# A change to a kernel

A Trainium2 kernel in raw Bass. Each change is traced through the code before it is run; then its result is given, and at the end why.

## The inputs

From the reference program:

~~~python
kernel_name = 'mk_conv_preact_d2_conv_nchw384_r2_e15f68'
~~~

The reference program's inputs, by name, type and shape:

~~~text
x: float32 [16, 192, 32, 32]
L0_conv_in_proj_w: float32 [844, 192]
L0_conv_conv_w: float32 [448, 1, 3, 3]
L0_conv_conv_b: float32 [448]
L0_conv_dt_bias: float32 [12]
L0_conv_A_log: float32 [12]
L0_conv_D: float32 [12]
L0_conv_norm_w: float32 [384]
L0_conv_norm_b: float32 [384]
L0_conv_out_proj_w: float32 [192, 384]
L1_conv_W_proj: float32 [416, 192]
L1_conv_b_proj: float32 [416]
L1_conv_A_log: float32 [192, 16]
L1_conv_D: float32 [192]
L1_conv_dt_bias: float32 [192]
L1_conv_W_out: float32 [192, 192]
L1_conv_b_out: float32 [192]
~~~

## The kernel

This version passes the check below. Parts that the changes do not touch are left out, as marked.

~~~python
from contextlib import ExitStack
import concourse.bass as bass
from concourse import mybir
ALU = mybir.AluOpType
ACT = mybir.ActivationFunctionType
F32 = mybir.dt.float32
BF16 = mybir.dt.bfloat16
AX_X = mybir.AxisListType.X
P = 128
B, C, H, W = 16, 192, 32, 32
L = H * W
Q = 128
NCH = L // Q
CB_ = C - P
GROUP = 6
GEPS = 1e-5
LEPS = 1e-5
DI = 384
NS = 32
NH = 12
HD = 32
XM = DI // P
CONVD = DI + 2 * NS
PROJ0 = 2 * DI + 2 * NS + NH
ZD = DI + NH
HPB = 4
NRB = NH // HPB
MASKED = -1e30
S1 = 16
PROJ1 = 2 * C + 2 * S1
BLK = 32
SG = P // BLK
NG = S1 // SG
NB = C // BLK
WB = P // BLK
HALF = L // 2
# ... lines 37 to 43 stand in the diff
CONV_ORDER = (0, 3, 1, 2)
CONV_AT = (3, 5, 7, 10)
IM_AT = (2, 3, 4, 7)
IM_FILLS = (2, 6, 4, 9)
CONV_BANKS = ((6, 7), (4, 5), (6, 7), (4, 5))
BC_CONV = 1
PW = W + 1
TAPW = 6
IML = (H + 2) * PW + 1
IMB = (H // 2 + 2) * PW + 1
STAGE = IML + 2
BSTAGE = IMB + 2
SSD_AT = 13
SSD_LAST = 9
PRE_AT = SSD_AT + 2 * (NCH - 1) + SSD_LAST
P1_AT = (4, 4, 5, 7, 7, 8, 9, 10)
EARLY_AT = 41
END_AT = (38, 10)
END_STEPS = 4
COL_DB, COL_D, COL_BC = C, 2 * P, 2 * C
WCOLS = 2 * C + 2 * S1
PIECE = (0, 2)
MID = 1
P1_TILES = (("dA", 0), ("BC", 0), ("xA", 0), ("xdB", 0), ("xdB", 1), ("dA", 1), ("xA", 1), ("BC", 1))
K_BC, K_XA, K_MID, K_D2, K_X2 = 2, 3, 5, 6, 7
K_ALL = len(P1_TILES)
BC_STORE_AT, MID_STORE_AT, LAST_STORE_AT = 5, 6, 8
OUT_AT = 19
SLOTS_DU, DRING, WRING, HRING, CRING = 4, 3, 2, 3, 6
LEAD = 3
BATCH = 2
BATCHES = UNITS // BATCH
HALF_BATCHES = HU // BATCH
WIDE = NG * WB
WIDE_BATCHES = WIDE // BATCH
def unit(i):
    p = i % HU
    if p < WIDE:
        return p // WB, p % WB
    return (p - WIDE) // (NB - WB), WB + (p - WIDE) % (NB - WB)
def last_of_group(i0, g):
# ... lines 85 to 94 stand in the diff
FIRST_USE = [min(i for i in range(UNITS) if block_load(i) == j) for j in range(LOADS)]
LAST_USE = [max(i for i in range(UNITS) if block_load(i) == j) for j in range(LOADS)]
class Signal:
    def __init__(self, sem, per_image):
        self.sem, self.per_image = sem, per_image
    def at(self, n, k):
        return n * self.per_image + k
class Steps:
    def __init__(self, eng, raised, n):
        self.eng, self.raised, self.n, self.done = eng, raised, n, 0
    def __call__(self, ins):
        self.done += 1
        ins.then_inc(self.raised.sem, 1)
        self.eng.wait_ge(self.raised.sem, self.raised.at(self.n, self.done))
def build(nc, scratch, x_d, inw_d, cw_d, cb_d, dtb_d, alog0_d, d0_d, nw_d, nb_d, outw_d,
          wp_d, bp_d, alog1_d, d1_d, dtb1_d, wo_d, bo_d, out_d):
    with ExitStack() as ctx:
        def sb(name, shape, dt=F32):
            return ctx.enter_context(nc.sbuf_tensor(name, shape, dt))
        def sem(name):
            return ctx.enter_context(nc.semaphore(name))
        def sig(name, per_image):
            return Signal(sem(name), per_image)
        bank = [ctx.enter_context(nc.psum_tensor(f"bank{i}", [P, 512], F32)) for i in range(8)]
        B_GATE, B_OUT, B_YSUM = 0, 1, 2
        B_XY, B_CBT, B_STATE = 3, 4, 5
        B_LAST = ((6, 7), (0, 1))
        FILL_BANKS = (3, 4, 5)
        B_CSUM = 3
        ROW_BANKS = (6, 6, 7)
        P1_BANKS = (3, 4, 5, 6, 7, 3, 5, 6)
        ident = sb("ident", [P, P])
# ... lines 127 to 189 left out
        at = [0]
# ... lines 191 to 199 left out
        im = [ssd[:, o:o + 2 * IML].rearrange("p (k d) -> p k d", d=IML) for o in (6 * HALF, 0)]
        imb = ssd[:, 6 * HALF + 2 * IML:6 * HALF + 2 * IML + 2 * IMB].rearrange("p (k d) -> p k d", d=IMB)
        x1a = [sb(f"x1a{p}", [P, L]) for p in range(2)]
        x1b = [sb(f"x1b{p}", [CB_, L]) for p in range(2)]
        xcm = sb("xcm", [P, 3, HALF])
        bcrep = sb("bcrep", [P, NG, 2, HALF])
        delta = sb("delta", [P, 3, HALF])
        u1 = sb("u1", [P, 3, HALF])
        durep = sb("durep", [P, SLOTS_DU, 2, HALF])
        dec = sb("dec", [P, DRING, HALF])
        def decay_of(i):
            return dec[:, DECAY_HOME[i] - 8, :] if DECAY_HOME[i] >= 8 else bank[DECAY_HOME[i]][:, :]
        wr = sb("wr", [P, WRING, HALF])
        bcm = ssd[0:2 * S1, 12 * HALF:14 * HALF].rearrange("p (h t) -> p h t", h=2)
        kept = scratch.rearrange("a w c l -> a (w c l)").rearrange("a (h c k t) -> a h c k t", h=2, c=C, k=2)
        bc_d = nc.dram_tensor("bc_rows", (2, S1, 2, HALF), F32, kind="Internal").ap()
        hst = sb("hst", [P, HRING, HALF])
        carry = sb("carry", [P, HU])
        hc = sb("hc", [P, CRING, HALF])
        cwr = hc[:, 0, 0:8 * 9].rearrange("p (b t) -> p b t", t=9)
        eye = hc[:, 1, 0:BLK]
        y1a = sb("y1a", [P, HALF])
        y1b = sb("y1b", [P, HALF])
        attv = ssd[:, 0:2 * NH * Q]
        sp_e = attv[:, 0:3 * HALF].rearrange("p (c d) -> p c d", d=HALF)
        sp_l = attv[:, 3 * HALF:6 * HALF].rearrange("p (c d) -> p c d", d=HALF)
# ... lines 226 to 258 left out
        row_ps = sig("row_ps", NCH * NRB)
        row_exp = sig("row_exp", NCH * NRB)
# ... lines 261 to 292 left out
        w_made = sig("w_made", UNITS)
        decay_ready = sig("decay_ready", UNITS)
        scanned = sig("scanned", UNITS)
        carried = sig("carried", HU)
        hc_ready = sig("hc_ready", UNITS)
        y_sum_ps = sig("y_sum_ps", BATCHES)
        y1_copied = sig("y1_copied", 4)
        x1_ps = sig("x1_ps", 4)
        o1_ps = sig("o1_ps", 4)
# ... lines 302 to 362 left out
        def _(sp):
# ... lines 364 to 410 left out
            assert n[0] == NLOADS, n
# ... lines 412 to 422 left out
            def read_block(j, par):
                hf, k = divmod(j, NB)
                src = kept[par, hf, k * BLK:(k + 1) * BLK, :, :].rearrange("d k t -> d (k t)").unsqueeze(1)
                dst = durep[:, j % SLOTS_DU, :, :].rearrange("p k t -> p (k t)")
                sp.dma_start(dst, bc(src, [BLK, SG, 2 * HALF])).then_inc(du_read[j % SLOTS_DU].sem, 16)
            def read_rows(hf, g):
                src = bc_d[hf, SG * g:SG * (g + 1), :, :].rearrange("n w t -> n (w t)").unsqueeze(0)
                dst = bcrep[:, g, :, :].rearrange("p w t -> p (w t)")
                sp.dma_start(dst, bc(src, [BLK, SG, 2 * HALF])).then_inc(bc_read[g].sem, 16)
            def reads(b, s, par, prev):
                if s == 0:
                    sp.wait_ge(kept_first.sem, kept_first.at(b, 16 * 2))
                    read_block(0, par)
                    read_block(1, par)
                    sp.wait_ge(kept_bc.sem, kept_bc.at(b, 16 * 2))
                    read_rows(0, 0)
                if s == 1:
                    if prev:
                        sp.wait_ge(scanned.sem, scanned.at(b - 1, LAST_USE[LOADS - 2] + 1))
                    read_block(2, par)
                    read_rows(0, 1)
                if s == 2:
                    if prev:
                        sp.wait_ge(scanned.sem, scanned.at(b - 1, LAST_USE[LOADS - 1] + 1))
                    read_block(3, par)
                    if prev:
                        sp.wait_ge(hc_ready.sem, hc_ready.at(b - 1, last_of_group(HU, 2) + 1))
                    read_rows(0, 2)
                if s == 3:
                    if prev:
                        sp.wait_ge(hc_ready.sem, hc_ready.at(b - 1, last_of_group(HU, 3) + 1))
                    read_rows(0, 3)
                for j in range(SLOTS_DU, LOADS):
                    free = LAST_USE[j - SLOTS_DU]
                    if s == free + LEAD:
                        sp.wait_ge(scanned.sem, scanned.at(b, free + 1))
                        read_block(j, par)
                for g in range(NG):
                    free = last_of_group(0, g)
                    if s == free + LEAD + 1:
                        sp.wait_ge(hc_ready.sem, hc_ready.at(b, free + 1))
                        read_rows(1, g)
            def shifted_copies(n, u, scan):
                m = CONV_ORDER[u]
                sp.wait_ge(fill_copied.sem, fill_copied.at(n, IM_FILLS[u]))
                if m == 1 and scan:
                    sp.wait_ge(delta_ready.sem, delta_ready.at(n - 1, 3))
                if m == 2:
                    sp.wait_ge(conv_ps.sem, conv_ps.at(n, 1))
                src, dst, w, slot = (stage[m % 2], im[m % 2], IML, m % 2) if m < XM else (bcst, imb, IMB, 2)
                for q in range(2):
                    for x in range(2):
                        for k in range(2):
# ... lines 476 to 482 stand in the diff
                        sp.dma_start(out_d[b - 1, P:C, :], x1b[1 - par][:, :]).then_inc(stored.sem, 16)
                    if scan:
                        for at, piece, kept in ((MID_STORE_AT, MID, kept_mid), (LAST_STORE_AT, 2, kept_second)):
                            if s == at:
                                sp.wait_ge(delta_ready.sem, delta_ready.at(b, piece + 1))
                                keep(par, 0, delta, piece, kept)
                                sp.wait_ge(u1_later.sem, u1_later.at(b, piece))
                                keep(par, 1, u1, piece, kept)
# ... lines 491 to 497 stand in the diff
                    if first:
                        for u, at in enumerate(IM_AT):
                            if s == at:
                                shifted_copies(b + 1, u, scan)
                if first:
                    sp.wait_ge(u1_first.sem, u1_first.at(b + 1, 1))
                    keep(1 - par, 1, u1, 0, kept_first)
                    if scan:
                        sp.wait_ge(hc_ready.sem, hc_ready.at(b, last_of_group(HU, 0) + 1))
                    keep(1 - par, 0, delta, 0, kept_first)
                    sp.wait_ge(p1_copied.sem, p1_copied.at(b + 1, K_BC))
                    keep_rows(0)
            traffic(-1, 1, False, False, True, True)
            traffic(0, 0, True, False, True, True)
            with sp.Fori(0, (B - 4) // 2) as i:
                traffic(2 * i + 1, 1, True, True, True, True)
                traffic(2 * i + 2, 0, True, True, True, True)
            traffic(B - 3, 1, True, True, True, True)
            traffic(B - 2, 0, True, True, True, False)
            traffic(B - 1, 1, True, True, False, False)
            traffic(B, 0, False, True, False, False)
            sp.wait_ge(stored.sem, B * 32)
        @block.gpsimd
        def _(pool):
            done = [0]
            def made_before(ins):
                done[0] += 1
                ins.then_inc(s_pool, 1)
                pool.wait_ge(s_pool, done[0])
            made_before(nc.gpsimd.memset(wt1b[CB_:P, :], 0.0))
            made_before(nc.gpsimd.memset(wt0b[CB_:P, :], 0.0))
            made_before(nc.gpsimd.memset(xnb[CB_:P, :], 0.0))
# ... lines 530 to 558 left out
            nc.gpsimd.memset(carry[:, :], 0.0).then_inc(s_const, 1)
# ... lines 560 to 588 left out
                nc.gpsimd.tensor_tensor(lrs[:, c % 2:c % 2 + 1], lve[:, c % 2:c % 2 + 1], neghalf[:, 0:1],
                                        ALU.pow).then_inc(lrs_ready.sem, 1)
            def first_block(n, s):
                c = chunk_at(s, 1)
                if c >= 0:
                    if c < NCH - 1:
                        scaled_x(n, c)
                    else:
                        pool.wait_ge(xt_copied.sem, xt_copied.at(n, NCH))
                c = chunk_at(s, 2)
                if c >= 0:
                    plus_dx(n, c)
                c = chunk_at(s, 4)
                if c >= 0:
                    layer_rstd(n, c)
                if s == PRE_AT + 3:
                    group_rstd(n, 1)
            def second_half(n, s, par):
                for piece in (MID, 2):
                    if s == piece + 1:
                        pool.wait_ge(delta_ready.sem, delta_ready.at(n, piece + 1))
                        pool.wait_ge(p1_copied.sem, p1_copied.at(n, (K_MID, K_X2)[piece - 1]))
                        nc.gpsimd.tensor_tensor(u1[:, piece, :], delta[:, piece, :], xcm[:, piece, :], ALU.mult).then_inc(u1_later.sem, 1)
            def states_by_c(n, i, prev):
                hf, (g, k) = i // HU, unit(i)
                pool.wait_ge(scanned.sem, scanned.at(n, i + 1))
                if k == 0:
                    pool.wait_ge(bc_read[g].sem, bc_read[g].at(n, 16 * (hf + 1)))
                if i == last_of_group(0, 0):
                    pool.wait_ge(kept_bc.sem, kept_bc.at(n, 16 * 4))
                if i >= CRING or prev:
                    pool.wait_ge(y_sum_ps.sem, y_sum_ps.at(n, (i - CRING) // BATCH + 1))
# ... lines 621 to 632 stand in the diff
                        first_block(b + 1, s)
                    if more and s == EARLY_AT + 4:
                        group_rstd(b + 2, 0)
            group_rstd(0, 0)
            passes(pool, run)
        @block.scalar
        def _(act):
            nc.scalar.preload_act_table_set(EXP_LN)
            act.wait_ge(s_const, 2)
            for j, (_, n, kn, outs) in enumerate(jobs):
                act.wait_ge(s_wps, j + 1)
                for dst, s, w in outs:
                    src = bank[j % 8][0:kn, s:s + w]
                    nc.scalar.copy(dst, src).then_inc(s_wev, 1)
            act.wait_ge(s_wload, 16 * NLOADS)
            nc.scalar.activation(aneg0[:, :], aneg0[:, :], ACT.Exp).then_inc(s_wev, 1)
            nc.scalar.activation(aneg1[:, :], aneg1[:, :], ACT.Exp).then_inc(s_wev, 1)
            act.wait_ge(s_prep, PREPS)
            def staged(t, r0):
                return t[:, r0 * PW + 1:r0 * PW + 1 + 16 * PW].rearrange("p (r w) -> p r w", w=PW)[:, :, 0:W]
            def copy_conv(n, u):
                m = CONV_ORDER[u]
                act.wait_ge(conv_ps.sem, conv_ps.at(n, u + 1))
                for h in range(2):
                    t = slice(h * HALF, (h + 1) * HALF)
                    for q in range(2):
                        if m < XM:
                            r, r0 = slice(q * 64, q * 64 + 64), slice(h * 64, h * 64 + 64)
                            bias = cb if q == h else cbx
                            ins = nc.scalar.activation(xs[m][r, t], bank[CONV_BANKS[u][q]][r0, :], ACT.Silu, bias=bias[r0, m:m + 1])
                        else:
                            r = slice(64 * h + NS * q, 64 * h + NS * (q + 1))
# ... lines 665 to 668 left out
            def copy_fill(n, k):
                ps = bank[FILL_BANKS[k % 3]]
                act.wait_ge(fill_ps.sem, fill_ps.at(n, k + 1))
                if k == 6:
                    ins = nc.scalar.copy(dtx[:, :, :].rearrange("p c h -> p (c h)"), ps[:, 0:NCH * NH])
                elif k == 4:
                    ins = nc.scalar.copy(staged(bcst, 1), ps[:, :].rearrange("p (r w) -> p r w", w=W))
                elif k == 5:
                    r = 17 * PW + 1
                    nc.scalar.copy(bcst[0:64, r:r + W], ps[0:64, 0:W])
                    ins = nc.scalar.copy(bcst[64:P, 1:W + 1], ps[64:P, 0:W])
                else:
# ... lines 681 to 683 left out
                    ins = nc.scalar.copy(staged(stage[m % 2], 1 + 16 * h), ps[:, :].rearrange("p (r w) -> p r w", w=W))
                ins.then_inc(fill_copied.sem, 1)
            def exp_rows(n, c, r):
                act.wait_ge(row_ps.sem, row_ps.at(n, NRB * c + r + 1))
# ... lines 688 to 695 left out
                ins.then_inc(row_exp.sem, 1)
            def first_block(n, s, step, par, last, again):
# ... lines 698 to 730 left out
                if c >= 0:
# ... lines 732 to 737 left out
                    nc.scalar.copy(xtok[:, c % 2, :], bank[B_XY][:, :]).then_inc(xt_copied.sem, 1)
# ... lines 739 to 743 left out
            def copy_projected(n, k, last):
                act.wait_ge(p1_ps.sem, p1_ps.at(n, k + 1))
                if k == 0 and last:
                    act.wait_ge(kept_mid.sem, kept_mid.at(n - 1, 16 * 4))
                    act.wait_ge(kept_second.sem, kept_second.at(n - 1, 16 * 2))
                what, h = P1_TILES[k]
                ps = bank[P1_BANKS[k]]
                if what == "xdB":
                    rows_h = slice(h * CB_, (h + 1) * CB_)
                    nc.scalar.copy(xcm[rows_h, MID, :], ps[0:CB_, :])
                    nc.scalar.copy(delta[rows_h, MID, :], ps[CB_:P, :]).then_inc(p1_copied.sem, 1)
                elif what == "BC":
                    nc.scalar.copy(bcm[:, h, :], ps[0:2 * S1, :]).then_inc(p1_copied.sem, 1)
                else:
                    dst = {"dA": delta, "xA": xcm}[what][:, PIECE[h], :]
                    nc.scalar.copy(dst, ps[:, :]).then_inc(p1_copied.sem, 1)
            def softplus_parts(n, h, step):
                cc = slice(h, h + 1)
                act.wait_ge(p1_copied.sem, p1_copied.at(n, (1, K_MID, K_D2)[h]))
                act.wait_ge(y_ps.sem, y_ps.at(n, NCH))
                step(nc.scalar.activation(sp_e[:, cc, :], delta[:, cc, :], ACT.Abs))
                nc.scalar.activation(sp_e[:, cc, :], sp_e[:, cc, :], ACT.Exp, scale=-1.0).then_inc(spe_ready.sem, 1)
                act.wait_ge(spe_ready.sem, spe_ready.at(n, h + 1))
                nc.scalar.activation(sp_l[:, cc, :], sp_e[:, cc, :], ACT.Ln, bias=1.0).then_inc(spl_ready.sem, 1)
            def second_half(n, s, par, step):
                if s == 0:
                    softplus_parts(n, MID, step)
                if s == 1:
                    softplus_parts(n, 2, step)
            def decay(n, i, prev, first):
                (g, k), j = unit(i), block_load(i)
                if i == FIRST_USE[j]:
                    read = du_read[j % SLOTS_DU]
                    act.wait_ge(read.sem, read.at(n, 16 * (j // SLOTS_DU + 1)))
# ... lines 778 to 788 stand in the diff
            def copy_wide(n, hf):
                act.wait_ge(y_sum_ps.sem, y_sum_ps.at(n, HALF_BATCHES * hf + WIDE_BATCHES))
                nc.scalar.copy(y1a[:, :], bank[B_YSUM][:, :]).then_inc(y1_copied.sem, 1)
            def copy_rest(n, hf):
                r = slice(hf * CB_, (hf + 1) * CB_)
                act.wait_ge(y_sum_ps.sem, y_sum_ps.at(n, HALF_BATCHES * (hf + 1)))
                nc.scalar.copy(y1b[r, :], bank[B_YSUM][r, :]).then_inc(y1_copied.sem, 1)
            def finish(n, s, h, par):
                j = s - END_AT[h]
                t = slice(h * HALF, (h + 1) * HALF)
                if j == 1:
                    act.wait_ge(o1_ps.sem, o1_ps.at(n, 2 * h + 1))
                    nc.scalar.activation(x1a[par][:, t], bank[B_LAST[h][0]][:, :], ACT.Identity,
                                         bias=boc[:, 0:1]).then_inc(out_ready.sem, 1)
                if j == 3:
                    act.wait_ge(o1_ps.sem, o1_ps.at(n, 2 * h + 2))
                    nc.scalar.activation(x1b[par][:, t], bank[B_LAST[h][1]][0:CB_, :], ACT.Identity,
                                         bias=boc[0:CB_, 1:2]).then_inc(out_ready.sem, 1)
# ... lines 807 to 828 stand in the diff
                        finish(b - 1, s, 1, 1 - par)
                    if scan:
                        finish(b, s, 0, par)
                assert not first or step.done == ACT_STEPS, step.done
            passes(act, run)
        @block.vector
        def _(dve):
            dve.wait_ge(s_const, 2)
            nc.vector.tensor_reduce(sel[:, :], ident[:, :].rearrange("p (c n) -> p c n", n=SG), AX_X, ALU.add).then_inc(s_prep, 1)
            nc.vector.tensor_reduce(eye, ident[:, :].rearrange("p (g c) -> p c g", c=BLK), AX_X, ALU.add).then_inc(s_prep, 1)
            dve.wait_ge(s_wload, 16 * NLOADS)
            dve.wait_ge(s_prep, 2)
            wv = wcv[:, :, :].rearrange("p (f b) c -> p f b c", f=2)
            taps = [BLK, 24, BLK]
            for r in range(4):
                rows = slice(r * BLK, (r + 1) * BLK)
                for off, tap in ((0, r % 2), (1, 2)):
                    if off == 0 or r % 2:
                        w = cwr[rows, :, :].rearrange("p b t -> p (b t)")[:, tap::3]
                        nc.vector.tensor_tensor(wv[rows, off, :, :], bc(eye[rows, :].unsqueeze(1), taps),
                                                bc(w.unsqueeze(2), taps), ALU.mult).then_inc(s_prep, 1)
            dve.wait_ge(s_wev, copies[-1] + 2)
            nc.vector.tensor_scalar(diag1a[:, :], ident[:, :], d1c[:, 0:1], None, ALU.mult).then_inc(s_prep, 1)
            nc.vector.tensor_scalar(diag1b[:, :], ident[:, :], d1c[:, 1:2], None, ALU.mult).then_inc(s_prep, 1)
            nc.vector.tensor_scalar(aneg0[:, :], aneg0[:, :], -1.0, None, ALU.mult).then_inc(s_prep, 1)
            nc.vector.tensor_scalar(aneg1[:, :], aneg1[:, :], -1.0, None, ALU.mult).then_inc(s_prep, 1)
            dve.wait_ge(s_prep, PREPS)
            def channel_stats(t, k, n, h):
                return nc.vector.bn_stats(st[0:n, k, h, :], t[:, h * HALF:(h + 1) * HALF])
            def channel_moments():
                nc.vector.memset(spare[:, :], 0.0)
                nc.vector.bn_aggr(mv[:, 0, :], st[:, 0, :, :].rearrange("p a s -> p (a s)")).then_inc(stats_ready.sem, 1)
                nc.vector.bn_aggr(mv[0:CB_, 1, :], st[0:CB_, 1, :, :].rearrange("p a s -> p (a s)")).then_inc(stats_ready.sem, 1)
# ... lines 862 to 908 left out
            def attention(n, c):
                dve.wait_ge(row_exp.sem, row_exp.at(n, NRB * (c + 1)))
# ... lines 911 to 1002 left out
                d = delta[:, cc, :]
                softplus(d, sp_e[:, cc, :], sp_l[:, cc, :], u1[:, cc, :], d, step).then_inc(delta_ready.sem, 1)
            def inputs(n, i, prev):
                hf, (g, k), j = i // HU, unit(i), block_load(i)
                if i == FIRST_USE[j]:
                    read = du_read[j % SLOTS_DU]
                    dve.wait_ge(read.sem, read.at(n, 16 * (j // SLOTS_DU + 1)))
                if k == 0:
                    dve.wait_ge(bc_read[g].sem, bc_read[g].at(n, 16 * (hf + 1)))
                for free, store, kept_all in ((LAST_USE[0], kept_mid, 16 * 4), (LAST_USE[2], kept_second, 16 * 2)):
                    if i == free:
                        dve.wait_ge(store.sem, store.at(n, kept_all))
                if i >= WRING or prev:
                    dve.wait_ge(scanned.sem, scanned.at(n, i - WRING + 1))
                nc.vector.tensor_tensor(wr[:, i % WRING, :], durep[:, j % SLOTS_DU, 1, :], bcrep[:, g, 0, :],
                                        ALU.mult).then_inc(w_made.sem, 1)
            def scan_unit(n, i, prev):
                hf, g = i // HU, i % HU
                dve.wait_ge(decay_ready.sem, decay_ready.at(n, i + 1))
                dve.wait_ge(w_made.sem, w_made.at(n, i + 1))
                if i >= HRING or prev:
                    dve.wait_ge(hc_ready.sem, hc_ready.at(n, i - HRING + 1))
                    if HRING <= i < HU + HRING:
                        dve.wait_ge(carried.sem, carried.at(n, i - HRING + 1))
                if hf:
                    dve.wait_ge(carried.sem, carried.at(n, g + 1))
                nc.vector.tensor_tensor_scan(hst[:, i % HRING, :], decay_of(i), wr[:, i % WRING, :],
                                             carry[:, g:g + 1] if hf else 0.0, ALU.mult, ALU.add).then_inc(scanned.sem, 1)
            early = Steps(dve, dve_early_steps, 0)
            loaded_stats(0, early)
            group_deviation(0, 0, early)
            group_variance(0, 0)
            def run(b, par, scan, end, first, more):
# ... lines 1036 to 1051 stand in the diff
                    if first:
                        first_block_later(b + 1, s, step, 1 - par, end)
                    if more and s == EARLY_AT:
                        loaded_stats(b + 2, early)
                    if more and s == EARLY_AT + 2:
                        group_deviation(b + 2, 0, early)
                    if more and s == EARLY_AT + 3:
                        group_variance(b + 2, 0)
                assert not first or step.done == DVE_STEPS, step.done
            passes(dve, run)
        @block.tensor
        def _(pe):
            pe.wait_ge(s_const, 2)
            pe.wait_ge(s_wload, 16 * NLOADS)
            for j, (src, n, kn, outs) in enumerate(jobs):
                if j >= 8:
                    pe.wait_ge(s_wev, copies[j - 8])
                nc.tensor.transpose(bank[j % 8][0:kn, 0:n], src, ident[0:n, 0:n]).then_inc(s_wps, 1)
            pe.wait_ge(s_prep, PREPS)
            pe.wait_ge(s_wev, copies[-1])
            def mm(out, lhsT, rhs, start, stop):
                return nc.tensor.matmul(out, lhsT, rhs, start=start, stop=stop, skip_group_check=True)
            def group_sum(out, stats):
                for m in range(2):
                    mm(out[:, m:m + 1], ga[:, m * P:(m + 1) * P], stats[0], True, False)
                    ins = mm(out[:, m:m + 1], gb[:, m * P:(m + 1) * P], stats[1], False, True)
                return ins
            def group_means(n, g):
                pe.wait_ge(stats_ready.sem, stats_ready.at(n, 2 * g + 2))
                group_sum(bank[4 - g][:, 0:2], (mv[:, 0, 0:1], mv[:, 1, 0:1])).then_inc(gmean_ps.sem, 1)
            def group_variances(n, g):
                pe.wait_ge(gdev_ready.sem, gdev_ready.at(n, g + 1))
                group_sum(bank[4][:, 2:4], (gq[:, 0:1], gq[:, 1:2])).then_inc(gvar_ps.sem, 1)
            def fill(n, k):
# ... lines 1086 to 1096 left out
                elif k in (4, 5):
                    w0 = ZD + DI
                    for h, (t0, w) in enumerate(((0, HALF), (HALF, HALF)) if k == 4 else ((HALF, W), (HALF - W, W))):
# ... lines 1100 to 1102 left out
                else:
                    m, h = FILL_TILES[k]
                    w0 = ZD + m * P
                    t = slice(h * HALF, (h + 1) * HALF)
# ... lines 1107 to 1111 left out
            def conv(n, u):
# ... lines 1113 to 1116 left out
                elif u >= 2:
# ... lines 1118 to 1120 left out
                for y in range(3):
                    for off in range(2):
                        for h in range(2):
                            for q in range(2):
                                for k in range(2):
# ... lines 1126 to 1129 left out
                                    elif h == 0:
# ... lines 1131 to 1208 left out
            def first_block(n, s, again):
# ... lines 1210 to 1224 left out
                if c >= 0:
# ... lines 1226 to 1228 left out
                    if c >= 1:
                        pe.wait_ge(row_exp.sem, row_exp.at(n, NRB * c - 1))
# ... lines 1231 to 1239 left out
                if c >= 0:
                    if c >= 1:
                        from_state(n, c)
                    pe.wait_ge(row_exp.sem, row_exp.at(n, NRB * c + 1))
# ... lines 1244 to 1247 left out
                if c >= 0:
                    if c >= 1:
                        pe.wait_ge(row_exp.sem, row_exp.at(n, NRB * c))
# ... lines 1251 to 1264 left out
            def project(n, k):
# ... lines 1266 to 1268 left out
                t = slice(h * HALF, (h + 1) * HALF)
                mm(o[0:w, :], wt1a[:, c0:c0 + w], xna[:, t], True, False)
                mm(o[0:w, :], wt1b[:, c0:c0 + w], xnb[:, t], False, True).then_inc(p1_ps.sem, 1)
            def start_rest(n, hf):
                r = slice(hf * CB_, (hf + 1) * CB_)
                pe.wait_ge(y1_copied.sem, y1_copied.at(n, 2 * hf + 1))
                pe.wait_ge(p1_copied.sem, p1_copied.at(n, K_MID))
                mm(bank[B_YSUM][r, :], diag1b[:, r], xcm[:, MID, :], True, False)
            def sum_states(n, k, prev):
                hf, kk = k // HALF_BATCHES, k % HALF_BATCHES
                if kk == 0:
                    if hf or prev:
                        pe.wait_ge(y1_copied.sem, y1_copied.at(n, 2 * hf))
                    pe.wait_ge(p1_copied.sem, p1_copied.at(n, (K_XA, K_X2)[hf]))
                    mm(bank[B_YSUM][:, :], diag1a[:, :], xcm[:, PIECE[hf], :], True, False)
                pe.wait_ge(hc_ready.sem, hc_ready.at(n, BATCH * (k + 1)))
                for i in range(BATCH * k, BATCH * (k + 1)):
                    g, blk = unit(i)
                    r0 = BLK * blk if blk < WB else hf * CB_ + BLK * (blk - WB)
                    ins = mm(bank[B_YSUM][r0:r0 + BLK, :], sel[:, :], hc[:, i % CRING, :], False, g == NG - 1)
                ins.then_inc(y_sum_ps.sem, 1)
            def finish(n, s, h, par):
                j = s - END_AT[h]
                if not 0 <= j < END_STEPS:
                    return
                r = slice(h * CB_, (h + 1) * CB_)
                t = slice(h * HALF, (h + 1) * HALF)
                m, late = divmod(j, 2)
                w, x1 = (P, CB_)[m], (x1a, x1b)[m]
                c = slice(m * P, m * P + w)
                o = bank[B_LAST[h][m]][0:w, :]
                if not late:
                    mm(o, ident[0:w, 0:w], x1[par][:, t], True, False).then_inc(x1_ps.sem, 1)
                else:
                    pe.wait_ge(x1_ps.sem, x1_ps.at(n, 2 * h + m + 1))
# ... lines 1304 to 1322 stand in the diff
                        if s == SSD_AT + 5:
                            pe.wait_ge(out_ready.sem, out_ready.at(b - 1, 4))
                    if scan:
# ... lines 1326 to 1332 stand in the diff
                        finish(b, s, 0, par)
                    if more and s == EARLY_AT + 1:
                        pe.wait_ge(p1_copied.sem, p1_copied.at(b + 1, 2))
                        group_means(b + 2, 0)
                    if more and s == EARLY_AT + 2:
                        group_variances(b + 2, 0)
            group_means(0, 0)
            group_variances(0, 0)
            passes(pe, run)
EXP_LN = "natural_log_exp_and_others"
NLOADS = 65
PREPS = 12
DVE_STEPS = 35
DVE_EARLY_STEPS = 4
ACT_STEPS = 2
DVE_MID_STEPS = 6
ACT_MID_STEPS = 2
FILL_TILES = {0: (0, 0), 1: (0, 1), 2: (1, 0), 3: (1, 1), 7: (2, 0), 8: (2, 1)}
TINY = 1.1754944e-38
_INS = [("x", (B, C, L)), ("L0_conv_in_proj_w", (PROJ0, C)), ("L0_conv_conv_w", (CONVD, 9)),
        ("L0_conv_conv_b", (CONVD,)), ("L0_conv_dt_bias", (NH,)), ("L0_conv_A_log", (NH,)),
        ("L0_conv_D", (NH,)), ("L0_conv_norm_w", (DI,)), ("L0_conv_norm_b", (DI,)),
        ("L0_conv_out_proj_w", (C, DI)), ("L1_conv_W_proj", (PROJ1, C)), ("L1_conv_b_proj", (PROJ1,)),
        ("L1_conv_A_log", (C, S1)), ("L1_conv_D", (C,)), ("L1_conv_dt_bias", (C,)),
        ("L1_conv_W_out", (C, C)), ("L1_conv_b_out", (C,))]
def kernel(**inputs):
    import numpy as _np
    import concourse.bacc as _bacc
    from concourse import mybir as _mybir
    from concourse.bass_utils import run_bass_kernel_spmd as _run
    nc = _bacc.Bacc("TRN2", target_bir_lowering=False, num_devices=1)
    arrays, args = {}, []
    for name, shape in _INS:
        a = _np.ascontiguousarray(inputs[name]).reshape(shape)
# ... lines 1367 to 1373 left out
~~~

## The check

Each version is built for the chip and then run in the instruction-level simulator with its race detector on. The run must end, and the outputs must be finite and agree with the reference within bounds. A version can fail by a data race, a semaphore race, a deadlock, NaN or inf, wrong values, a read of memory that it has not written, or a refusal by the build. The simulator fills memory that was never written with NaN and refuses most reads of bytes that still belong to an earlier tile.

## Change 1, to the kernel above

~~~diff
--- before.py
+++ after.py
@@ -37,7 +37,10 @@
 CPH = HALF // Q
 HU = NG * NB
 UNITS = 2 * HU
-SLOTS = UNITS
+STEPS = 48
+UNITS_IN_STEP = [1, 1, 1, 1, 3, 1, 2, 1, 2, 1, 1, 2] + 28 * [1] + [0, 1, 0, 1, 0, 0, 1, 0]
+assert len(UNITS_IN_STEP) == STEPS and sum(UNITS_IN_STEP) == UNITS
+UNITS_AT = [range(sum(UNITS_IN_STEP[:s]), sum(UNITS_IN_STEP[:s + 1])) for s in range(STEPS)]
 FILLS = 9
 FILL_AT = (0, 0, 1, 1, 1, 1, 2, 2, 2)
 FILL_COPY_AT = (0, 0, 1, 1, 2, 2, 2, 3, 3)
@@ -85,10 +88,11 @@
     return i0 + WIDE + (NB - WB) * (g + 1) - 1
 def block_load(i):
     return i // HU * NB + unit(i)[1]
+FRONT_UNITS, ROW_UNITS, LAST_UNITS = 10, (36, 41), 42
 def decay_bank(i):
-    if i < 8 or i >= 38:
+    if i < FRONT_UNITS or i >= LAST_UNITS:
         return i % 2
-    return 6 + i % 2 if 31 <= i < 36 else None
+    return 6 + i % 2 if ROW_UNITS[0] <= i < ROW_UNITS[1] else None
 DECAY_HOME = [i % DRING + 8 if decay_bank(i) is None else decay_bank(i) for i in range(UNITS)]
 DECAY_BEFORE = [max((j for j in range(i - UNITS, i) if DECAY_HOME[j % UNITS] == DECAY_HOME[i])) for i in range(UNITS)]
 LOADS = 2 * NB
@@ -476,7 +480,7 @@
                             r, r0 = (2 * q + x) * BLK, (2 * q + k) * BLK
                             sp.dma_start(dst[r:r + BLK, k, :], src[r0:r0 + BLK, x:x + w]).then_inc(im_landed[slot].sem, 16)
             def traffic(b, par, scan, end, first, load_next):
-                for s in range(SLOTS):
+                for s in range(STEPS):
                     if end and s == OUT_AT:
                         sp.wait_ge(out_ready.sem, out_ready.at(b - 1, 4))
                         sp.dma_start(out_d[b - 1, 0:P, :], x1a[1 - par][:, :]).then_inc(stored.sem, 16)
@@ -491,7 +495,8 @@
                         if s == BC_STORE_AT:
                             sp.wait_ge(p1_copied.sem, p1_copied.at(b, K_ALL))
                             keep_rows(1)
-                        reads(b, s, par, end)
+                        for i in UNITS_AT[s]:
+                            reads(b, i, par, end)
                     if load_next and s == PRE_AT + 2:
                         sp.wait_ge(x1_ready.sem, x1_ready.at(b + 1, 2 * NCH))
                         load_x(b + 2)
@@ -621,12 +626,13 @@
                 nc.gpsimd.tensor_tensor(hc[:, i % CRING, :], hst[:, i % HRING, :], bcrep[:, g, 1, :],
                                         ALU.mult).then_inc(hc_ready.sem, 1)
             def run(b, par, scan, end, first, more):
-                for s in range(SLOTS if scan or first else 2):
-                    if s < 2:
-                        if end:
-                            states_by_c(b - 1, UNITS - 2 + s, False)
-                    elif scan:
-                        states_by_c(b, s - 2, end)
+                for s in range(STEPS if scan or first else 2):
+                    for i in UNITS_AT[s]:
+                        if i < 2:
+                            if end:
+                                states_by_c(b - 1, UNITS - 2 + i, False)
+                        elif scan:
+                            states_by_c(b, i - 2, end)
                     if scan:
                         second_half(b, s, par)
                     if first:
@@ -778,11 +784,11 @@
                 free = DECAY_BEFORE[i]
                 if free >= 0 or prev:
                     act.wait_ge(scanned.sem, scanned.at(n, free + 1))
-                if first and i == 31:
+                if first and i == ROW_UNITS[0]:
                     act.wait_ge(row_exp.sem, row_exp.at(n + 1, NRB * NCH))
-                if first and i == 38:
+                if first and i == LAST_UNITS:
                     act.wait_ge(gated.sem, gated.at(n + 1, NCH))
-                if first and i == 39:
+                if first and i == LAST_UNITS + 1:
                     act.wait_ge(x1_ready.sem, x1_ready.at(n + 1, 2 * NCH))
                 nc.scalar.activation(decay_of(i), durep[:, j % SLOTS_DU, 0, :], ACT.Exp,
                                      scale=aneg1[:, g * NB + k:g * NB + k + 1]).then_inc(decay_ready.sem, 1)
@@ -807,22 +813,24 @@
             def run(b, par, scan, end, first, more):
                 step = Steps(act, act_steps, b + 1)
                 mid_step = Steps(act, act_mid_steps, b)
-                for s in range(SLOTS if scan or first else END_AT[1] + END_STEPS):
+                for s in range(STEPS if scan or first else END_AT[1] + END_STEPS):
                     if scan:
-                        decay(b, s, end, first)
+                        for i in UNITS_AT[s]:
+                            decay(b, i, end, first)
                     if scan:
                         second_half(b, s, par, mid_step)
                     if first:
                         first_block(b + 1, s, step, 1 - par, scan, end)
                     if scan:
-                        if 2 <= s < HU + 2:
-                            act.wait_ge(scanned.sem, scanned.at(b, s - 1))
-                            nc.scalar.copy(carry[:, s - 2:s - 1], hst[:, (s - 2) % HRING, HALF - 1:HALF]).then_inc(carried.sem, 1)
-                        for hf in range(2):
-                            if s == hf * HU + BATCH * WIDE_BATCHES + 2:
-                                copy_wide(b, hf)
-                        if s == HU + 2:
-                            copy_rest(b, 0)
+                        for i in UNITS_AT[s]:
+                            if 2 <= i < HU + 2:
+                                act.wait_ge(scanned.sem, scanned.at(b, i - 1))
+                                nc.scalar.copy(carry[:, i - 2:i - 1], hst[:, (i - 2) % HRING, HALF - 1:HALF]).then_inc(carried.sem, 1)
+                            for hf in range(2):
+                                if i == hf * HU + BATCH * WIDE_BATCHES + 2:
+                                    copy_wide(b, hf)
+                            if i == HU + 2:
+                                copy_rest(b, 0)
                     if end:
                         if s == 2:
                             copy_rest(b - 1, 1)
@@ -1036,16 +1044,18 @@
                 step = Steps(dve, dve_steps, b + 1)
                 early = Steps(dve, dve_early_steps, b + 2)
                 mid_step = Steps(dve, dve_mid_steps, b)
-                for s in range(SLOTS if scan or first else END_AT[1] + END_STEPS):
+                for s in range(STEPS if scan or first else END_AT[1] + END_STEPS):
                     if first:
                         first_block_soon(b + 1, s, step, 1 - par, scan, end)
-                    if s == 0:
-                        if end:
-                            scan_unit(b - 1, UNITS - 1, False)
-                    elif scan:
-                        scan_unit(b, s - 1, end)
+                    for i in UNITS_AT[s]:
+                        if i == 0:
+                            if end:
+                                scan_unit(b - 1, UNITS - 1, False)
+                        elif scan:
+                            scan_unit(b, i - 1, end)
+                        if scan:
+                            inputs(b, i, end)
                     if scan:
-                        inputs(b, s, end)
                         for piece in (MID, 2):
                             if s == piece:
                                 softplus_piece(b, piece, mid_step)
@@ -1304,19 +1314,22 @@
                     pe.wait_ge(y1_copied.sem, y1_copied.at(n, 2 * (h + 1)))
                     mm(o, wo1a[:, c], y1a[:, :], False, False)
                     mm(o, wo1b[r, c], y1b[r, :], False, True).then_inc(o1_ps.sem, 1)
+            def sums(b, i, scan, end):
+                if i in (0, BATCH):
+                    if end:
+                        sum_states(b - 1, BATCHES - 2 + i // BATCH, False)
+                elif scan and i > 2 and (i - 2) % BATCH == 0:
+                    sum_states(b, (i - 2) // BATCH - 1, end)
+                for hf in range(2):
+                    if scan and i == hf * HU + WIDE + 3:
+                        start_rest(b, hf)
             def run(b, par, scan, end, first, more):
-                for s in range(SLOTS if scan or first else END_AT[1] + END_STEPS):
-                    if s in (0, BATCH):
-                        if end:
-                            sum_states(b - 1, BATCHES - 2 + s // BATCH, False)
-                    elif scan and s > 2 and (s - 2) % BATCH == 0:
-                        sum_states(b, (s - 2) // BATCH - 1, end)
-                    for hf in range(2):
-                        if scan and s == hf * HU + WIDE + 3:
-                            start_rest(b, hf)
+                for s in range(STEPS if scan or first else END_AT[1] + END_STEPS):
+                    for i in UNITS_AT[s]:
+                        sums(b, i, scan, end)
                     if end:
                         if scan and s == END_AT[1]:
-                            pe.wait_ge(scanned.sem, scanned.at(b, 8))
+                            pe.wait_ge(scanned.sem, scanned.at(b, FRONT_UNITS))
                         if not scan and s == END_AT[1]:
                             pe.wait_ge(scanned.sem, scanned.at(b - 1, UNITS))
                         finish(b - 1, s, 1, 1 - par)
@@ -1326,7 +1339,7 @@
                         if first and s == END_AT[0]:
                             pe.wait_ge(row_exp.sem, row_exp.at(b + 1, NRB * NCH))
                         if s == END_AT[0]:
-                            pe.wait_ge(scanned.sem, scanned.at(b, 36))
+                            pe.wait_ge(scanned.sem, scanned.at(b, ROW_UNITS[1]))
                     if first:
                         first_block(b + 1, s, end if scan else None)
                     if scan:
~~~

### Trace

1. Hunks in order.
 - Constants: `SLOTS` gives way to `STEPS = 48`, `UNITS_IN_STEP` and `UNITS_AT`.
 - Decay homes: banks 0/1 for units below 10 and from 42, banks 6/7 for units 36 to 40, the `dec` ring elsewhere. `DECAY_HOME` and `DECAY_BEFORE` follow.
 - SP: `traffic` loops over steps and calls `reads` per unit (`durep`, `bcrep`, `du_read`, `bc_read`).
 - Pool: `states_by_c` per unit (`hc`, `hc_ready`).
 - ACT: the `decay` waits move to units 36, 42 and 43. `decay`, the carry copies, `copy_wide` and `copy_rest` go per unit (`carry`, `y1a`, `y1b`, `y1_copied`).
 - DVE: `scan_unit` and `inputs` go per unit (`hst`, `wr`, `scanned`, `w_made`).
 - PE: a new `sums` runs per unit (bank 2, `y_sum_ps`). The `scanned` waits before `finish` become 10 and 41.

2. The table. NG = 4, NB = 6, WB = 4, so HU = 24, UNITS = 48, WIDE = 16, WIDE_BATCHES = 8, HALF_BATCHES = 12. The first twelve entries sum to 1+1+1+1+3+1+2+1+2+1+1+2 = 17. Then 28 ones bring 45, and the tail of eight entries brings 3, which makes 48. The lengths are 12 + 28 + 8 = 48. Both terms of the assert hold.
 Steps 0 to 3 hold units 0 to 3, step 4 holds 4 to 6, step 5 holds 7, step 6 holds 8 and 9, step 7 holds 10, step 8 holds 11 and 12, step 11 holds 15 and 16. From step 12 to 39 the unit is s + 5: step 31 has 36, step 37 has 42, step 38 has 43, step 39 has 44. Units 45, 46 and 47 fall at steps 41, 43 and 46.

3. Short runs. With neither `scan` nor `first`, ACT, DVE and PE run 14 steps and Pool runs 2. The Pool's units 0 and 1 lie in steps 0 and 1, the PE's units 0 and 2 in steps 0 and 2, the DVE's unit 0 in step 0. The tail of image b-1 is therefore emitted in full.

4. Front banks. Do units 8 and 9, now in banks 0 and 1, collide with `finish(b - 1, s, 1, ...)`, which uses `B_LAST[1]` = (0, 1) from step 10? The PE waits `scanned.at(b, FRONT_UNITS)`, which is units 0 to 9. Unit 9's scan is issued on DVE with i = 10 in step 7, so the wait is both sufficient and reachable. Unit 10 uses home 10 % 3 + 8, in `dec`.

5. Row banks. Unit 36 goes into bank 6 at step 31, the step at which unit 31 stood before. It waits for all of `row_exp`. `finish(b, s, 0, ...)` uses banks 6 and 7 from step 38 and first waits `scanned.at(b, 41)`, so unit 40 is scanned; its scan is at i = 41, step 36. This pair is ordered.

6. Late banks. Unit 42 (bank 0, `B_GATE`) waits `gated` and unit 43 (bank 1, `B_OUT`) waits `x1_ready`, now in steps 37 and 38, one earlier than before. Could ACT wait for something that needs its own later step? The last chunk starts at 13 + 14 = 27 and has phases up to 9, so step 36. The producing lines are left out. What is printed shows no work of ACT at step 37 or later that feeds them.

7. SP reads. Block 4 is read at i = LAST_USE[0] + LEAD = 12 + 3 = 15, step 11, after `scanned` reaches 13; unit 16 first uses it, also at step 11, and ACT and DVE wait `du_read`. `inputs` for unit 12 (step 8) waits `kept_mid`, issued by SP at step 6, and unit 14 (step 10) waits `kept_second`, issued at step 8. Those stores come earlier in SP's stream than the reads that wait on them. No cycle is visible here.

8. Now `y1a`, a single [P, HALF] buffer that holds half 0 and then half 1. The writer is `nc.scalar.copy(y1a[:, :], bank[B_YSUM][:, :])` in `copy_wide`, guarded only by `y_sum_ps.at(n, HALF_BATCHES * hf + WIDE_BATCHES)`. The reader is `mm(o, wo1a[:, c], y1a[:, :], False, False)` in `finish`, at j = 1 and j = 3. For h = 0 with `END_AT` = (38, 10), those are PE steps 39 and 41. What keeps half 1's copy from landing before these reads?

9. Before the change, `copy_wide(b, 1)` ran at s = 24 + 16 + 2 = 42 and waited for 20 batches. Batch 19 was issued by PE at s = 42, since (42 - 2) // 2 - 1 = 19. That lies after `finish` at steps 39 and 41. The Trainium skill's TensorE page says that matmuls start and complete in program order, so the twentieth `y_sum_ps` implied that both reads of `y1a` were over. The protection was the PE's issue order, with no semaphore of its own.

10. After the change, batch 19 is issued by `sums(b, 42, ...)`, in PE step 37. ACT meets i = 42 in its step 37 and calls `copy_wide(b, 1)`, whose wait for 20 is satisfied by step 37's matmuls. `END_AT` is not touched by the diff, so `finish` for half 0 still reads at 39 and 41. The overwrite is no longer held behind the reads.

11. Is it a race, or an ordered wrong read? In PE step 38, `sums(b, 43, ...)` meets `i == hf * HU + WIDE + 3` = 43 and calls `start_rest(b, 1)`, which does `pe.wait_ge(y1_copied.sem, y1_copied.at(n, 2 * hf + 1))`, that is, the third `y1_copied` of the image. Those increments come in order from ACT: `copy_wide(0)` at unit 18, `copy_rest(0)` at unit 26, `copy_wide(1)` at unit 42. The PE thus passes step 38 only after the half-1 copy has completed, and reads `y1a` at step 39 afterwards. Write and read are ordered by a semaphore, and the copy itself follows the earlier `y_sum_ps`. The race detector has nothing to object to on this buffer; the bytes are simply those of half 1.

12. Consequence. `finish(b, s, 0, par)` adds `wo1a` times the y of tokens 512 to 1023 into the outputs of tokens 0 to 511, for both channel groups m = 0 and m = 1. `y1b[r, :]` with r for half 0 is still right, because `copy_rest(b, 1)` writes other rows in the next run. Half 1's finish, at steps 10 to 13 of the next run, reads the right `y1a`, since the next `copy_wide(b + 1, 0)` is at unit 18, step 13: its needed batch 7 comes from PE unit 18, also step 13, where `sums` precedes `finish` j = 3. That is a second exposure: j = 3 of h = 1 is issued after batch 7 in step 13, and ACT may overwrite `y1a` while that matmul reads. Before, unit 18 came at s = 18.

13. Is that second case ordered? `start_rest(b, 0)` is at unit 19, step 14, after the read, so no wait stands between `copy_wide(b, 0)` and the j = 3 matmul of step 13. The ACT copy waits only for batch 7, which precedes that matmul. In the same step, ACT's `finish` j = 3 waits `o1_ps.at(b - 1, 4)`. Which comes first on ACT? In `run`, the unit loop with `copy_wide` stands before `if end:` and its `finish`, so the copy is not behind `o1_ps`. The write of `y1a` and the PE read are therefore unordered: a data race, in every run with `scan` and `end`, first at b = 1.

14. Which is met first? The half-0 misread happens in run b = 0, steps 39 and 41, and is finite and silent during execution. The race of step 13 in run b = 1 comes later, yet a detector stops the run when it sees it, while values are compared only at the end. The two accesses are certain to be unordered on every schedule, since PE may wait for x1 (`x1_ps`) while ACT proceeds.

15. Forecast: the version fails. The build has no new operands to refuse. The wrong values of step 11 are certain, but the unordered `y1a` write against the `finish` matmul should be reported by the race detector before outputs are compared. A data race ranks first, wrong values second.

Verdict before the run: it fails with a data race (chance of passing: 4 in 100).

### Result

The version failed with a data race.

~~~text
RaceCondition: Single-core race (core 0)
WRITE(y1a) without proper synchronization with prior op READ(y1a) which is PE instruction #1594, but this WRITE is only synchronized with PE instructions through #1593.
Prior Instruction I-13083 :  PE Matmult wait:S[y1_copied]>=R[PE_tmp_13070] out=[dt.float32@bank1_set:[[512, 64], [1, 512]]] in=[dt.float32@y1a_set:[[512, 128], [1, 512]], dt.float32@wo1a_set+128:[[192, 128], [1, 64]]] start_tensor_calc=False stop_tensor_calc=False tile_size=(128, 64) tile_position=(0, 0) 
Current Instruction I-3948 : ACT TensorCopy wait:S[y_sum_ps]>=R[Activation_tmp_3945] out=[dt.float32@y1a_set:[[512, 128], [1, 512]]] in=[dt.float32@bank2_set:[[512, 128], [1, 512]]]  update:S[y1_copied]++1
~~~

## Trying a fix

Step 13 found this fault: ACT's `copy_wide(b, 0)` writes `y1a`, covered only through PE instruction #1593 by `y_sum_ps`, while #1594, the `wo1a` columns from 128 into bank1, still reads it. Steps 8 to 12 found the same slip for half 0. Both reads must precede the counted batch.

~~~diff
--- before.py
+++ after.py
@@ -39,5 +39,5 @@
 UNITS = 2 * HU
 STEPS = 48
-UNITS_IN_STEP = [1, 1, 1, 1, 3, 1, 2, 1, 2, 1, 1, 2] + 28 * [1] + [0, 1, 0, 1, 0, 0, 1, 0]
+UNITS_IN_STEP = [1, 1, 1, 1, 3, 1, 2, 1, 2, 1, 1, 2] + 25 * [1] + 5 * [0] + 6 * [1]
 assert len(UNITS_IN_STEP) == STEPS and sum(UNITS_IN_STEP) == UNITS
 UNITS_AT = [range(sum(UNITS_IN_STEP[:s]), sum(UNITS_IN_STEP[:s + 1])) for s in range(STEPS)]
@@ -62,5 +62,5 @@
 P1_AT = (4, 4, 5, 7, 7, 8, 9, 10)
 EARLY_AT = 41
-END_AT = (38, 10)
+END_AT = (38, 9)
 END_STEPS = 4
 COL_DB, COL_D, COL_BC = C, 2 * P, 2 * C
~~~

Half 1 now finishes at step 12, before batch 7 at step 13. Units 42 to 47 fall at steps 42 to 47, so batch 19 follows the half-0 reads at 39 and 41. The table still has 48 entries summing to 48. `scanned` 10 is issued at step 7, before PE's wait at step 9. The risk is an order in left-out lines that the packed front units disturb. Chance of passing: 80 in 100.

The patched version passed the check.

The run confirms that the patched table and `END_AT` build and pass together; neither was tested alone, and the patched version was not run on a chip. It cures the fault: both halves' reads are issued before the batch that `copy_wide` counts. It gives up part of the change: units 42 to 47 return to their old steps, with steps 37 to 41 empty. The protection still rests on PE's issue order.

## Why change 1 failed

`copy_wide`'s wait on `y_sum_ps` covers PE's matmuls only up to the one that raises the counted increment. The architecture page gives the ground: engines are ordered only by semaphores, and unsynchronised access to one memory is a real hazard. In the passing kernel unit 18 stood at step 18, after PE steps 11 and 13; matmuls complete in program order (the TensorE page), so batch 7 implied that both reads were over. A chip may overwrite `y1a` under the matmul; not run there.

The trace in hindsight. Step 13 decided it. Step 14 is false in one reason: "since PE may wait for x1 (`x1_ps`) while ACT proceeds". The matmul that raises `x1_ps` is at j = 2, step 12, ahead of batch 7, so that wait is already met when batch 7 completes; the accesses are unordered because no wait of `copy_wide` covers the later read. Two earlier sentences also go too far. Step 11's "The race detector has nothing to object to on this buffer" holds only for half 0's pair; step 12's "reads the right `y1a`" holds for j = 1 only, as the end of that step and step 13 correct.

Step 6 rested on left-out lines. The reported write, in run b = 1 at the earliest, stands in ACT's stream behind steps 37 and 38 of run b = 0, so the failed run got past both waits there. It settles no later image, and the patched version does not test it, since it puts units 42 and 43 back at steps 42 and 43. The second fault, half 0's `finish` at steps 39 and 41 reading half 1's `y1a`, was not run to a comparison. The patched version lacks it, since batch 19, which releases `copy_wide(b, 1)`, is issued at step 42.

To carry over. When units move to other steps while other work keeps its step numbers, recheck each buffer whose reuse was guarded only by one engine's issue order: list its last read and find an increment, ordered after that read, that the overwrite waits for.
